# Rescheduled attention pipeline: earlier preparation lead, respaced turn-bank slots, later output turns, moved routing start

A Trainium2 kernel in raw Bass, reviewed for correctness before it was run.

## The reference

~~~python
import numpy as np
import jax
import jax.numpy as jnp
def _softmax(x, axis=-1):
    return jax.nn.softmax(x, axis=axis)
def _gelu(x):
    return jax.nn.gelu(x, approximate=True)
def _silu(x):
    return jax.nn.silu(x)
def _sigmoid(x):
    return jax.nn.sigmoid(x)
def _layernorm(x, axis=-1, eps=1e-05):
    m = jnp.mean(x, axis=axis, keepdims=True)
    v = jnp.var(x, axis=axis, keepdims=True)
    return (x - m) / jnp.sqrt(v + eps)
def _scatter_add(tgt, idx, src, axis=0):
    return tgt.at[idx].add(src)
def _segment_sum(src, seg, n):
    return jax.ops.segment_sum(src, seg, n)
kernel_name = 'mk_flamingo_gated_d1_seqx_r4_252ca5'
def setup_inputs(seed: int=0):
    np.random.seed(seed)
    _w = jnp.asarray
    def _rec_inputs():
        import jax
        import jax.numpy as jnp
        _rk = jax.random.key(seed)
        x = -0.0003929 + 0.9999 * jax.random.normal(jax.random.fold_in(_rk, 1), (16, 100, 512), jnp.float32)
        _lenS = 100 - jax.random.randint(jax.random.fold_in(_rk, 7), (16,), 0, max(1, 100 // 4) + 1, jnp.int32)
        _lenS2 = 361 - jax.random.randint(jax.random.fold_in(_rk, 8), (16,), 0, max(1, 361 // 4) + 1, jnp.int32)
        _ctx_2048P = jax.random.normal(jax.random.fold_in(_rk, 11), (16, 16, 512), jnp.float32)
        _ctx_2048c = jax.random.dirichlet(jax.random.fold_in(_rk, 511), 0.3 * jnp.ones((16,), jnp.float32), (16, 361))
        _ctx_2048t = jnp.einsum('bsk,bkd->bsd', _ctx_2048c, _ctx_2048P)
        _ctx_2048t = _ctx_2048t * jax.lax.rsqrt(jnp.mean(jnp.square(_ctx_2048t)) + 1e-12) * 0.953939
        ctx_2048 = -0.000514642 + 1.00011 * (_ctx_2048t + 0.3 * jax.random.normal(jax.random.fold_in(_rk, 611), (16, 361, 512), jnp.float32))
        _g = jax.random.normal(jax.random.fold_in(_rk, 9001), (2, 1), jnp.float32)
        _g = jnp.sign(_g) * jnp.maximum(jnp.abs(_g), 1.0) + (_g == 0) * 1.0
        g_xattn = _g[0]
        g_ffn = _g[1]
        return (x, ctx_2048, g_xattn, g_ffn)
    x, ctx_2048, g_xattn, g_ffn = _rec_inputs()
    def _L0_xattn_setup():
        import jax, jax.numpy as jnp
        import numpy as np
        DIM = 512
        NHEADS = 32
        HEAD_DIM = DIM // NHEADS
        EPS = 1e-06
        def _rmsnorm(t):
            return t * jax.lax.rsqrt(jnp.mean(t * t, axis=-1, keepdims=True) + EPS)
        key = jax.random.key(seed)
        kx, kc, kq, kk, kv = jax.random.split(key, 5)
        x = jax.random.normal(kx, (2, 1024, DIM), dtype=jnp.float32)
        context = jax.random.normal(kc, (2, 128, DIM), dtype=jnp.float32)
        std = 0.02
        Wq = jax.random.normal(kq, (DIM, DIM), dtype=jnp.float32) * std
        Wk = jax.random.normal(kk, (DIM, DIM), dtype=jnp.float32) * std
        Wv = jax.random.normal(kv, (DIM, DIM), dtype=jnp.float32) * std
        return {'x': x, 'context': context, 'Wq': Wq, 'Wk': Wk, 'Wv': Wv}
    _L0_xattn_all = _L0_xattn_setup()
    _L0_xattn_in = {k: v for k, v in _L0_xattn_all.items() if k in ('Wq', 'Wk', 'Wv')}
    del _L0_xattn_all
    def _L0_ffn_setup():
        import jax, jax.numpy as jnp
        import numpy as np
        B, S, D, F, E, K = (2, 512, 512, 1024, 8, 1)
        def _silu_mul(gu):
            g, u = jnp.split(gu, 2, axis=-1)
            return jax.nn.silu(g) * u
        def _moe_forward(hidden_states, router_w, w_gate_up, w_down, shared_gate_up, shared_down, top_k=K):
            b, s, d = hidden_states.shape
            x = hidden_states.reshape(-1, d)
            router_logits = x @ router_w.T
            topk_vals, topk_ids = jax.lax.top_k(router_logits, top_k)
            gate = jax.nn.sigmoid(topk_vals.astype(jnp.float32)).astype(x.dtype)
            xs = (x[:, None, :] * gate[:, :, None]).reshape(-1, d)
            ids_flat = topk_ids.reshape(-1)
            n_experts = w_gate_up.shape[0]
            def body(acc, inp):
                wg, wd, e = inp
                h = _silu_mul(xs @ wg)
                o = h @ wd
                mask = (ids_flat == e)[:, None]
                return (acc + jnp.where(mask, o, jnp.zeros((), o.dtype)), None)
            acc0 = jnp.zeros_like(xs)
            routed, _ = jax.lax.scan(body, acc0, (w_gate_up, w_down, jnp.arange(n_experts)))
            routed = routed.reshape(-1, top_k, d).sum(1)
            shared = _silu_mul(x @ shared_gate_up) @ shared_down
            return (routed + shared).reshape(b, s, d)
        key = jax.random.key(seed)
        ks = jax.random.split(key, 6)
        scale = 0.02
        return {'hidden_states': jax.random.normal(ks[0], (B, S, D), jnp.float32), 'router_w': jax.random.normal(ks[1], (E, D), jnp.float32) * scale, 'w_gate_up': jax.random.normal(ks[2], (E, D, 2 * F), jnp.float32) * scale, 'w_down': jax.random.normal(ks[3], (E, F, D), jnp.float32) * scale, 'shared_gate_up': jax.random.normal(ks[4], (D, 2 * F), jnp.float32) * scale, 'shared_down': jax.random.normal(ks[5], (F, D), jnp.float32) * scale}
    _L0_ffn_all = _L0_ffn_setup()
    _L0_ffn_in = {k: v for k, v in _L0_ffn_all.items() if k in ('router_w', 'w_gate_up', 'w_down', 'shared_gate_up', 'shared_down')}
    del _L0_ffn_all
    return {'x': x, 'ctx_2048': ctx_2048, 'g_xattn': g_xattn, 'g_ffn': g_ffn, 'L0_xattn_Wq': _L0_xattn_in['Wq'], 'L0_xattn_Wk': _L0_xattn_in['Wk'], 'L0_xattn_Wv': _L0_xattn_in['Wv'], 'L0_ffn_router_w': _L0_ffn_in['router_w'], 'L0_ffn_w_gate_up': _L0_ffn_in['w_gate_up'], 'L0_ffn_w_down': _L0_ffn_in['w_down'], 'L0_ffn_shared_gate_up': _L0_ffn_in['shared_gate_up'], 'L0_ffn_shared_down': _L0_ffn_in['shared_down']}
def reference(x, ctx_2048, g_xattn, g_ffn, L0_xattn_Wq, L0_xattn_Wk, L0_xattn_Wv, L0_ffn_router_w, L0_ffn_w_gate_up, L0_ffn_w_down, L0_ffn_shared_gate_up, L0_ffn_shared_down):
    import jax
    import jax.numpy as jnp
    def _L0_xattn_ref(x, context, Wq, Wk, Wv):
        import jax, jax.numpy as jnp
        import numpy as np
        DIM = 512
        NHEADS = 32
        HEAD_DIM = DIM // NHEADS
        EPS = 1e-06
        def _rmsnorm(t):
            return t * jax.lax.rsqrt(jnp.mean(t * t, axis=-1, keepdims=True) + EPS)
        b, n, _ = x.shape
        m = context.shape[1]
        q = x @ Wq.T
        k_raw = context @ Wk.T
        v_raw = context @ Wv.T
        q = q.reshape(b, n, NHEADS, HEAD_DIM).transpose(0, 2, 1, 3)
        kv = jnp.concatenate([k_raw, v_raw], axis=-1)
        kv = kv.reshape(b, m, NHEADS, HEAD_DIM, 2)
        k = kv[..., 0].transpose(0, 2, 1, 3)
        v = kv[..., 1].transpose(0, 2, 1, 3)
        q = _rmsnorm(q)
        k = _rmsnorm(k)
        scale = HEAD_DIM ** (-0.5)
        scores = jnp.einsum('bhnd,bhmd->bhnm', q, k) * scale
        attn = jax.nn.softmax(scores, axis=-1)
        out = jnp.einsum('bhnm,bhmd->bhnd', attn, v)
        return out.transpose(0, 2, 1, 3).reshape(b, n, NHEADS * HEAD_DIM)
    def _L0_ffn_ref(hidden_states, router_w, w_gate_up, w_down, shared_gate_up, shared_down):
        import jax, jax.numpy as jnp
        import numpy as np
        B, S, D, F, E, K = (2, 512, 512, 1024, 8, 1)
        def _silu_mul(gu):
            g, u = jnp.split(gu, 2, axis=-1)
            return jax.nn.silu(g) * u
        def _moe_forward(hidden_states, router_w, w_gate_up, w_down, shared_gate_up, shared_down, top_k=K):
            b, s, d = hidden_states.shape
            x = hidden_states.reshape(-1, d)
            router_logits = x @ router_w.T
            topk_vals, topk_ids = jax.lax.top_k(router_logits, top_k)
            gate = jax.nn.sigmoid(topk_vals.astype(jnp.float32)).astype(x.dtype)
            xs = (x[:, None, :] * gate[:, :, None]).reshape(-1, d)
            ids_flat = topk_ids.reshape(-1)
            n_experts = w_gate_up.shape[0]
            def body(acc, inp):
                wg, wd, e = inp
                h = _silu_mul(xs @ wg)
                o = h @ wd
                mask = (ids_flat == e)[:, None]
                return (acc + jnp.where(mask, o, jnp.zeros((), o.dtype)), None)
            acc0 = jnp.zeros_like(xs)
            routed, _ = jax.lax.scan(body, acc0, (w_gate_up, w_down, jnp.arange(n_experts)))
            routed = routed.reshape(-1, top_k, d).sum(1)
            shared = _silu_mul(x @ shared_gate_up) @ shared_down
            return (routed + shared).reshape(b, s, d)
        return _moe_forward(hidden_states, router_w, w_gate_up, w_down, shared_gate_up, shared_down)
    x = x + jnp.tanh(g_xattn[0]) * _L0_xattn_ref(_layernorm(x, axis=-1), ctx_2048, L0_xattn_Wq, L0_xattn_Wk, L0_xattn_Wv)
    x = x + jnp.tanh(g_ffn[0]) * _L0_ffn_ref(_layernorm(x, axis=-1), L0_ffn_router_w, L0_ffn_w_gate_up, L0_ffn_w_down, L0_ffn_shared_gate_up, L0_ffn_shared_down)
    return x
_drawn_inputs = setup_inputs
def setup_inputs(seed=0):
    import zlib
    import numpy as np
    out = dict(_drawn_inputs(seed))
    spreads = {}
    factors = {}
    for name, (base, spread) in spreads.items():
        noise = np.random.default_rng([zlib.crc32(name.encode()), seed]).standard_normal(out[name].shape)
        drawn = base * np.exp(spread * noise) if base else spread * noise
        out[name] = jnp.asarray(drawn.astype(out[name].dtype))
    for name, factor in factors.items():
        out[name] = (out[name] * factor).astype(out[name].dtype)
    return out
~~~

## The kernel before

This version passed the check below.

Parts that the change does not touch are left out, as marked.

~~~python
from contextlib import ExitStack
import concourse.bass as bass
from concourse import mybir
F32 = mybir.dt.float32
F32R = mybir.dt.float32r
F16 = mybir.dt.float16
I32 = mybir.dt.int32
U32 = mybir.dt.uint32
ALU = mybir.AluOpType
ACT = mybir.ActivationFunctionType
AX = mybir.AxisListType
MULT, ADD, SUB = ALU.mult, ALU.add, ALU.subtract
P = 128
LN_EPS = 1e-5
RMS_EPS = 1e-6
RSQRT_MAGIC = 0x5F3759DF
RSQRT_STEPS = 10
RMS_EVENTS = 1 + RSQRT_STEPS
HD = 16
GH = 4
HW = 2 * HD
LEAD = 18
PLACE = (0, 1, 3, 2)
TILE = (0, 1, 3, 2)
VALUE_AT = (0, 2, 5)
HEADS_AT = (1, 3, 6, 4)
PROJECTION_TILE = (0, 0, 1, 1, 3, 2, 2)
SRC_SLOTS = (-3, 0, 6, 13)
WEIGHT_SLOTS = (-7, 0, 1, 1, 12, 13)
RMS_SLOTS = (16, 19, 26)
RMS_TILES = (slice(0, 2), slice(3, 4), slice(2, 3))
RMS_OF = (0, 0, 2, 1)
PACK_SLOTS = (18, 19, 28, 21)
PACK_T_SLOTS = ((22,), (24,), (32,), (26, 27))
PACK_T_AT = (0, 1, 4, 2)
PV_SLOT = 3
OUT_SLOTS = (14, 28)
X_PARTS = ((0, 1), (1, 4), (4, 8), (8, 12), (12, 16))
X_SLOTS = (None, -14, 4, 28, 52)
ROUTE_SLOT = 364
X1_SLOT = 8
PAIR = ((0, 0), (0, 1), (1, 0))
CT = 4
FQ = 256
KF = FQ // P
NT = 2
TR = 112
SLOTS = NT * TR
ROUTE_V = 19
ROUTE_STEPS = 15
class Waits:
    def __init__(self, engine):
        self.engine, self.seen = engine, {}
    def wait_ge(self, sem, value):
        if value > self.seen.get(sem.name, 0):
            self.engine.wait_ge(sem, value)
            self.seen[sem.name] = value
class Kernel:
    pass
def carver(arena):
    offset = 0
    def carve(rows, shape, dt):
        nonlocal offset
        count = 1
        for n in shape:
            count *= n
        words = -(-count * mybir.dt.size(dt) // 4)
        view = arena[0:rows, offset:offset + words]
        offset += words
        assert offset <= arena.shape[1]
        if dt != arena.dtype:
            view = view.bitcast(dt)[:, 0:count]
        if len(shape) == 1:
            return view
        names = " ".join("abcd"[:len(shape)])
        return view.rearrange(f"p ({names}) -> p {names}", **dict(zip("abcd", shape)))
    return carve
def lay_out(k, nc, stack):
    def sem(name):
        return stack.enter_context(nc.semaphore(name))
    def sb(name, shape, dt, scope=stack):
        return scope.enter_context(nc.sbuf_tensor(name, shape, dt))
    k.bank = [stack.enter_context(nc.psum_tensor(f"bank{i}", [P, 512], F32)) for i in range(4)]
    k.score_banks = stack.enter_context(nc.psum_tensor("score_banks", [P, 4, 512], F32))
    k.bank += [k.score_banks[:, i, :] for i in range(4)]
    N, B, D, KD, H = k.N, k.B, k.D, k.KD, k.H
    k.ident32 = sb("ident32", [P, P], F32)
    k.ident16 = sb("ident16", [P, P], F16)
    k.gates = sb("gates", [P, 2], F32)
    k.x_all = sb("x_all", [N, B, D], F32)
    k.ln_raw = sb("ln_raw", [N, B, 6], F32)
    k.ln_mv = sb("ln_mv", [N, B, 2], F32)
    k.ln_var = sb("ln_var", [N, B], F32)
    k.ln_rstd = sb("ln_rstd", [N, B], F32)
    k.ln_tmp = sb("ln_tmp", [N, B], F32)
    arena_r = sb("arena_f32r", [P, 2 * 3 * KD * D + 2 * 2 * KD * P + 32], F32R)
    arena = sb("arena_f32", [P, 2 * KD * k.M + (1 + 1 + k.NMT + 1) * D], F32)
    carve_r, carve = carver(arena_r), carver(arena)
    scope = ExitStack()
    with scope:
        def buf(name, shape, dt):
            return sb(name, shape, dt, scope)
        k.wqT = [carve_r(P, [KD, D], F32R) for _ in range(2)]
        k.wkvT = [carve_r(P, [KD, 2, D], F32R) for _ in range(2)]
        k.ctx_raw = [carve(P, [KD, k.M], F32) for _ in range(2)]
        k.srcT = [[carve_r(P, [KD, P], F32R) for _ in range(2)] for _ in range(2)]
        k.xn = carve(N, [D], F32)
        k.square = carve(P, [D], F32)
        k.k_raw = carve(P, [k.NMT, D], F32)
        k.q_raw = carve(N, [D], F32)
        k.sumsq = [buf(f"sumsq{i}", [P, k.NMT + 1, H], F32) for i in range(2)]
        k.rms = [buf(f"rms{i}", [P, k.NMT + 1, H], F32) for i in range(2)]
        k.rms_tmp = buf("rms_tmp", [P, k.NMT + 1, H], F32)
        k.normed = [buf(f"normed{i}", [P, D], F32) for i in range(2)]
        k.k_pack = [buf(f"k_pack{t}", [P, H, HW], F16) for t in range(k.NMT)]
        k.q_pack = buf("q_pack", [N, 2, H, HW], F16)
        k.kT = [buf(f"kT{i}", [P, H // GH, k.NMT * P], F16) for i in range(2)]
        k.qT = [buf(f"qT{i}", [P, 2, H // GH, N], F16) for i in range(2)]
        k.w_stage = [buf(f"w_stage{i}", [P, KD, D], F32) for i in range(2)]
        k.values = [buf(f"values{i}", [P, k.NMT, H, HD + 1], F32) for i in range(3)]
        k.probs = [buf(f"probs{i}", [P, GH, GH, N], F32) for i in range(2)]
        k.outT = [buf(f"outT{i}", [P, 4, N], F32) for i in range(2)]
        k.heads_out = buf("heads_out", [N, H // 2, HD], F32)
        k.inv_sum = buf("inv_sum", [N, H], F32)
    E, CW, NCH, MS = k.E, k.CW, k.NCH, k.MAX_SWEEPS
    PART = KD * FQ
    carve_r, carve = carver(arena_r), carver(arena)
    def late(name, shape, dt):
        return sb(name, shape, dt)
    k.w_raw = [carve(P, [PART], F32) for _ in range(2)]
    k.w_split = [[[carve_r(P, [PART], F32R) for _ in range(2)] for _ in range(3)]]
    k.xnT = [[carve_r(P, [KD, CW], F32R) for _ in range(2)] for _ in range(2)]
    k.wrT = [carve_r(P, [KD, P], F32R) for _ in range(2)]
    k.rows = [carve(P, [D], F32) for _ in range(4)]
    k.logitsT = carve(E, [CW], F32)
    k.logits = carve(N, [CT, E], F32)
    k.top = carve(N, [CT, E], F32)
    k.top_index = carve(N, [CT, E], U32)
    k.expert = carve(N, [CT], F32)
    k.gate = carve(N, [CT], F32)
    k.gate_rstd = carve(N, [CT], F32)
    k.onehot = carve(N, [CT, E], F16)
    k.counted = carve(N, [2, E], F16)
    k.chunk_count = carve(N, [E], F32)
    k.place = carve(N, [CT, E], F32)
    k.slot_f = carve(N, [CT], F32)
    k.slot = carve(N, [B], I32)
    k.token_id = carve(N, [B], I32)
    k.columns = carve(N, [E], F32)
    k.list_base = carve(N, [E], F32)
    k.before = carve(N, [N], F16)
    k.ones16 = carve(N, [N], F16)
    k.sweep_edges = carve(1, [MS], F32)
    k.sweeps_f = carve(1, [2], F32)
    k.sweeps = carve(1, [1], I32)
    k.none_fill = carve(P, [E * k.CAP // P], I32)
    k.list_ids = carve(P, [E, NT], I32)
    k.w_raw += [late(f"w_raw{i}", [P, PART], F32) for i in range(2, 4)]
    k.xnT += [[late(f"xnT_{p}{c}", [P, KD, CW], F32R) for p in ("hi", "lo")] for c in range(2, NCH)]
    k.w_split += [[[late(f"w{n}{s}_{p}", [P, PART], F32R) for p in ("hi", "lo")]
                   for n in ("gate", "up", "down")] for s in range(1, 3)]
    k.hT = [[late("hT_hi0", [P, KF, CW], F32R), late("hT_lo0", [P, KF, CW], F32R)],
            [late("hT_hi1", [P, KF, CW], F32R), carve_r(P, [KF, CW], F32R)]]
    k.hidden = [carve(P, [CW], F32) for _ in range(2)]
    k.y_rows = [late(f"y_rows{i}", [P, D], F32) for i in range(NT)]
    lay_out_semaphores(k, sem)
def lay_out_semaphores(k, sem):
    k.x_in = [sem(f"x_in{i}") for i in range(len(X_PARTS))]
    k.ctx_in = [sem(f"ctx_in{i}") for i in ("_even", "_odd", "_rest")]
    k.weights_in = [sem(f"weights_in{i}") for i in range(4)]
    k.gates_in, k.router_in, k.lists_cleared, k.table_out, k.x2_out = (
        sem(n) for n in ("gates_in", "router_in", "lists_cleared", "table_out", "x2_out"))
    k.rows_out = [sem(f"rows_out{i}") for i in range(4)]
    k.gates_ready, k.ident32_made, k.ident16_made, k.constants_made = (
        sem(n) for n in ("gates_ready", "ident32_made", "ident16_made", "constants_made"))
    k.w_high, k.w_low = (sem(n) for n in ("w_high", "w_low"))
    k.ln_v, k.xn_made = (sem(n) for n in ("ln_v", "xn_made"))
    k.src_turned, k.src_high, k.src_low, k.projected = (
        sem(n) for n in ("src_turned", "src_high", "src_low", "projected"))
    k.v_copied, k.raw_copied, k.squared, k.summed = (
        sem(n) for n in ("v_copied", "raw_copied", "squared", "summed"))
    k.rms_v, k.scaled = (sem(n) for n in ("rms_v", "scaled"))
    k.pack_high, k.pack_low, k.pack_turned, k.kt_copied = (
        sem(n) for n in ("pack_high", "pack_low", "pack_turned", "kt_copied"))
    k.scored, k.exped, k.weighted, k.outs_cleared, k.outs_taken, k.out_turned, k.finish_v, k.x1_made = (
        sem(n) for n in ("scored", "exped", "weighted", "outs_cleared", "outs_taken", "out_turned",
                         "finish_v", "x1_made"))
    k.moe_constants, k.router_zero, k.router_turned, k.router_high, k.router_low = (
        sem(n) for n in ("moe_constants", "router_zero", "router_turned", "router_high", "router_low"))
    k.rt_normal, k.rt_turned, k.rt_high, k.rt_low, k.rt_small = (
        sem(n) for n in ("rt_normal", "rt_turned", "rt_high", "rt_low", "rt_small"))
    k.logits_made, k.logits_copied, k.logits_turned, k.gate_tanh, k.ranked, k.xs_made = (
        sem(n) for n in ("logits_made", "logits_copied", "logits_turned", "gate_tanh", "ranked", "xs_made"))
    k.counts_made, k.sweeps_v = (sem(n) for n in ("counts_made", "sweeps_v"))
    k.shared_down, k.x2_made, k.y_cleared = (sem(n) for n in ("shared_down", "x2_made", "y_cleared"))
    k.first = sweep_semaphores(sem, "first", it0=16, u0=4)
    k.again = sweep_semaphores(sem, "again", it0=0, u0=0)
class Sweep:
    pass
def sweep_semaphores(sem, name, it0, u0):
    r = Sweep()
    r.name, r.it0, r.u0 = name, it0, u0
    r.w_in = [sem(f"{name}_w_in{i}") for i in range(4)]
    r.w_high, r.w_low = sem(f"{name}_w_high"), sem(f"{name}_w_low")
    r.gu, r.silu, r.mult = sem(f"{name}_gu"), sem(f"{name}_silu"), sem(f"{name}_mult")
    r.h_high, r.h_low, r.routed_down = (sem(f"{name}_{n}") for n in ("h_high", "h_low", "routed_down"))
    r.ids_in = sem(f"{name}_ids_in")
    r.rows_in = [sem(f"{name}_rows_in{i}") for i in range(4)]
    r.xt_turned, r.xt_high, r.xt_low = (sem(f"{name}_{n}") for n in ("xt_turned", "xt_high", "xt_low"))
    r.residual_in = [sem(f"{name}_residual_in{i}") for i in range(NT)]
    r.y_added = sem(f"{name}_y_added")
    r.y_out = [sem(f"{name}_y_out{i}") for i in range(NT)]
    return r
def preparing(k, s):
    return [(b, s - prep_start(b)) for b in range(k.B) if -4 <= s - prep_start(b) < 40]
def prep_start(b):
    return 24 * (b - 2) + LEAD
def scoring(k, s):
    return [(b, s - 24 * b) for b in range(k.B) if 0 <= s - 24 * b < 40]
def unit_at(k, s):
    return (s // 24, s % 24 // 12, s % 12 // 4) if 0 <= s < 24 * k.B and s % 4 == 0 else None
def turn_order(k):
    order = []
    for s in range(k.first_slot, k.last_slot):
        for b, j in preparing(k, s):
            order += [("src", b)] if j == SRC_SLOTS[2] else []
            order += [("pack", b, t, half) for t in range(4) for half in range(len(PACK_T_SLOTS[t]))
                      if j == PACK_T_SLOTS[t][half]]
        for b, i in scoring(k, s):
            order += [("out", b, z) for z in range(2) if i == OUT_SLOTS[z]]
    return order, {name: n for n, name in enumerate(order)}
def projection_end(i):
    return (12 * i + 11) * 24 // 84
def taken_slot(i):
    return projection_end(i) + 1
def pe_attention(k):
    PE, w = k.PE, Waits(k.PE)
    for s in range(k.first_slot, k.last_slot):
        if unit_at(k, s + 1):
            pe_scores(k, PE, w, s + 1)
        for b, j in preparing(k, s):
            if j == SRC_SLOTS[2]:
                pe_turn_source(k, PE, w, b)
            for n in range(84):
                if n * 24 // 84 == j:
                    pe_project(k, PE, w, b, n)
            for t in range(4):
                for half in range(len(PACK_T_SLOTS[t])):
                    if j == PACK_T_SLOTS[t][half]:
                        pe_turn_pack(k, PE, w, b, t, half)
        for b, i in scoring(k, s):
            for z in range(2):
                if i == OUT_SLOTS[z]:
                    pe_turn_outputs(k, PE, w, b, z)
            for u in range(6):
                if i == 4 * u + PV_SLOT:
                    pe_weighted_values(k, PE, w, b, u // 3, u % 3)
        if s == ROUTE_SLOT - 1:
            pe_turn_router(k, PE, w)
        if 0 <= s - ROUTE_SLOT < ROUTE_STEPS:
            pe_route(k, PE, w, 0, s - ROUTE_SLOT)
    return w
def wait_turn_bank(k, w, name):
    place = k.turn_place[name]
    if place:
        kind, *at = k.turn_names[place - 1]
        if kind == "src":
            w.wait_ge(k.src_low, 4 * at[0] + 3)
        elif kind == "out":
            w.wait_ge(k.finish_v, 4 * at[0] + 2 * at[1] + 2)
        else:
            w.wait_ge(k.kt_copied, 5 * at[0] + PACK_T_AT[at[1]] + at[2] + 1)
def pe_turn_source(k, PE, w, b):
    w.wait_ge(k.ident32_made, 2)
    w.wait_ge(k.xn_made, b + 1)
    wait_turn_bank(k, w, ("src", b))
    bank = k.bank[0]
    for j in range(k.KD):
        turned = PE.transpose(bank[:, P * j:P * j + k.N], k.xn[:, P * j:P * j + P], k.ident32[0:k.N, 0:k.N])
    turned.then_inc(k.src_turned, 1)
def pe_project(k, PE, w, b, n):
    i, m = divmod(n, 12)
    t = PROJECTION_TILE[i]
    rows, j, (a, c) = k.rows_of(t), m // 3, PAIR[m % 3]
    place = 7 * b + i
    bank = k.bank[2 + (place + 1) % 2]
    kind = 2 if t == k.NMT else 0 if i in VALUE_AT else 1
    weight = k.wqT[c][:, j] if kind == 2 else k.wkvT[c][:, j, 1 - kind, :]
    w.wait_ge(k.w_low, 2 * kind + j // 2 + 1)
    if m == 0:
        w.wait_ge(k.src_low, 4 * b + PLACE[t] + 1)
        if place >= 2:
            b_, i_ = divmod(place - 2, 7)
            if i_ in VALUE_AT:
                w.wait_ge(k.v_copied, 3 * b_ + VALUE_AT.index(i_) + 1)
            else:
                w.wait_ge(k.squared, 4 * b_ + PLACE[HEADS_AT.index(i_)] + 1)
    product = PE.matmul(bank[0:rows, :], k.srcT[PLACE[t] % 2][a][:, j, 0:rows], weight, start=(m == 0), stop=(m == 11))
    if m == 11:
        product.then_inc(k.projected, 1)
def pe_turn_pack(k, PE, w, b, t, half):
    w.wait_ge(k.ident16_made, 1)
    rows, pack = (P, k.k_pack[t]) if t < k.NMT else (k.N, k.q_pack)
    w.wait_ge(k.pack_low, 4 * b + PLACE[t] + 1)
    wait_turn_bank(k, w, ("pack", b, t, half))
    blocks = k.H // GH
    heads = (pack[:] if t < k.NMT else pack[:, half]).rearrange("p (a g) c -> p a (g c)", g=GH)
    for a in range(blocks):
        turned = PE.transpose(turned_pack(k)[:, a, 0:rows], heads[0:rows, a, :], k.ident16[0:rows, 0:rows])
    turned.then_inc(k.pack_turned, 1)
def turned_pack(k):
    return k.bank[0][:].bitcast(F16).rearrange("p (a r) -> p a r", a=k.H // GH)
def pe_scores(k, PE, w, s):
    b, z, t = unit_at(k, s)
    n = s // 4
    w.wait_ge(k.kt_copied, 5 * b + (5 if t == k.NMT - 1 else 4))
    w.wait_ge(k.exped, n)
    for r in range(GH):
        block = GH * z + r
        for part in range(2):
            for j in range(GH):
                rows = slice(HW * j, HW * j + HW)
                product = PE.matmul(k.score_banks[:, j, k.N * r:k.N * r + k.N],
                                    k.kT[b % 2][rows, block, P * t:P * t + P], k.qT[b % 2][rows, part, block, :],
                                    start=(part == 0), stop=(part == 1))
    product.then_inc(k.scored, 1)
def pe_weighted_values(k, PE, w, b, z, t):
    n = 6 * b + 3 * z + t
    m = k.rows_of(t)
    w.wait_ge(k.outs_cleared, 1)
    w.wait_ge(k.v_copied, 3 * b + t + 1)
    w.wait_ge(k.exped, n + 1)
    w.wait_ge(k.outs_taken, 2 * b + z)
    for r in range(GH):
        for j in range(GH):
            product = PE.matmul(k.bank[1][HW * j:HW * j + HD + 1, k.N * r:k.N * r + k.N],
                                k.values[b % 3][0:m, t, 16 * z + GH * r + j, :], k.probs[n % 2][0:m, j, r, :],
                                start=(t == 0 and r == 0), stop=(t == k.NMT - 1 and r == GH - 1),
                                skip_group_check=True)
    product.then_inc(k.weighted, 1)
def pe_turn_outputs(k, PE, w, b, z):
    w.wait_ge(k.outs_taken, 2 * b + z + 1)
    wait_turn_bank(k, w, ("out", b, z))
    bank = k.bank[0]
    for j in range(4):
        turned = PE.transpose(bank[0:k.N, P * j:P * j + P], k.outT[z][:, j, :], k.ident32[:])
    turned.then_inc(k.out_turned, 1)
def act_attention(k):
    A, w = k.A, Waits(k.A)
    for i, g in enumerate((k.g_xattn, k.g_ffn)):
        A.dma_start(k.gates[:, i:i + 1], g.rearrange("(a n) -> a n", a=1).to_broadcast([P, 1])).then_inc(k.gates_in, 16)
    for s in range(k.first_slot, k.last_slot):
        for n in (n for n, at in enumerate(WEIGHT_SLOTS) if prep_start(0) + at == s):
            act_weight_high(k, A, w, n)
        if s == -13:
            w.wait_ge(k.constants_made, k.n_constants)
        if unit_at(k, s):
            act_exp(k, A, w, s)
        if s == -13:
            w.wait_ge(k.gates_in, 32)
            A.activation(k.gates[:], k.gates[:], ACT.Tanh).then_inc(k.gates_ready, 1)
        for b, j in preparing(k, s):
            for p in range(4):
                if j == SRC_SLOTS[p] + 1:
                    act_source_high(k, A, w, b, TILE[p])
            for n in range(7):
                if j == taken_slot(n):
                    if n in VALUE_AT:
                        act_copy_values(k, A, w, b, PROJECTION_TILE[n])
                    else:
                        act_take_heads(k, A, w, b, PROJECTION_TILE[n])
            for t in range(4):
                if j == PACK_SLOTS[t] + 1:
                    act_pack_high(k, A, w, b, t)
                for half in range(len(PACK_T_SLOTS[t])):
                    if j == PACK_T_SLOTS[t][half] + 1:
                        act_copy_pack(k, A, w, b, t, half)
        for b, i in scoring(k, s):
            for z in range(2):
                if i == 12 * z + 8 + PV_SLOT + 1:
                    act_take_outputs(k, A, w, b, z)
        if s == ROUTE_SLOT - 1:
            act_router_high(k, A, w)
        if 0 <= s - ROUTE_SLOT < ROUTE_STEPS:
            act_route(k, A, w, 0, s - ROUTE_SLOT)
        if 0 <= s - ROUTE_SLOT - ROUTE_STEPS < 2:
            act_part_high(k, k.first, A, w, s - ROUTE_SLOT - ROUTE_STEPS)
    return w
def weight_views(k, n):
    kind, half = divmod(n, 2)
    j = slice(2 * half, 2 * half + 2)
    split = [t[:, j, :] for t in k.wqT] if kind == 2 else [t[:, j, 1 - kind, :] for t in k.wkvT]
    return k.w_stage[kind % 2][:, j, :], *split
def act_weight_high(k, A, w, n):
    src, high, _ = weight_views(k, n)
    w.wait_ge(k.weights_in[n % 4], 16 * (n // 4 + 1))
    A.activation(high, src, ACT.Copy).then_inc(k.w_high, 1)
def source_views(k, b, t):
    rows = k.rows_of(t)
    if t < k.NMT:
        src = k.ctx_raw[b % 2][:, :, P * t:P * t + rows]
    else:
        src = k.bank[0][:].rearrange("p (k r) -> p k r", k=k.KD)[:, :, 0:rows]
    return src, *(s[:, :, 0:rows] for s in k.srcT[PLACE[t] % 2])
def act_source_high(k, A, w, b, t):
    src, high, _ = source_views(k, b, t)
    n = 4 * b + PLACE[t]
    if t < k.NMT:
        w.wait_ge(k.ctx_in[b % 2], 16 * (b // 2 + 1))
        w.wait_ge(k.ctx_in[2], 16 if b or t else 0)
    else:
        w.wait_ge(k.src_turned, b + 1)
    if n >= 2:
        w.wait_ge(k.projected, 7 * ((n - 2) // 4) + HEADS_AT[TILE[(n - 2) % 4]] + 1)
    A.activation(high, src, ACT.Copy).then_inc(k.src_high, 1)
def projection_bank(k, b, i):
    return k.bank[2 + (7 * b + i + 1) % 2]
def act_take_heads(k, A, w, b, t):
    i = HEADS_AT[t]
    rows = k.rows_of(t)
    dst = k.k_raw[0:rows, t, :] if t < k.NMT else k.q_raw
    psum = projection_bank(k, b, i)[0:rows, :]
    n = 4 * b + PLACE[t]
    w.wait_ge(k.projected, 7 * b + i + 1)
    w.wait_ge(k.scaled, n - 3)
    A.activation(dst, psum, ACT.Copy).then_inc(k.raw_copied, 1)
    w.wait_ge(k.summed, n)
    A.activation(k.square[0:rows, :], psum, ACT.Square).then_inc(k.squared, 1)
def act_copy_values(k, A, w, b, t):
    m = k.rows_of(t)
    psum = projection_bank(k, b, VALUE_AT[t])[0:m, :].rearrange("p (h d) -> p h d", d=HD)
    w.wait_ge(k.projected, 7 * b + VALUE_AT[t] + 1)
    w.wait_ge(k.weighted, 6 * (b - 2))
    A.activation(k.values[b % 3][0:m, t, :, 0:HD], psum, ACT.Copy).then_inc(k.v_copied, 1)
def pack_views(k, t):
    if t < k.NMT:
        pack = k.k_pack[t]
        return k.rows_of(t), k.k_raw[:, t, :], pack[:].unsqueeze(2)[:, :, :, 0:HD], pack[:, :, HD:HW]
    pack = k.q_pack[:, 0].rearrange("p h (s d) -> p h s d", s=2)
    return k.N, k.q_raw, pack, k.q_pack[:, 1, :, 0:HD]
def normed_view(k, t):
    return k.normed[PLACE[t] % 2][0:k.rows_of(t), :].rearrange("p (h d) -> p h d", d=HD)
def act_pack_high(k, A, w, b, t):
    rows, _, high, _ = pack_views(k, t)
    w.wait_ge(k.scaled, 4 * b + PLACE[t] + 1)
    w.wait_ge(k.pack_turned, 5 * (b - 1) + PACK_T_AT[t] + len(PACK_T_SLOTS[t]))
    src = normed_view(k, t).unsqueeze(2)
    A.activation(high[0:rows], src if t < k.NMT else src.to_broadcast([rows, k.H, 2, HD]), ACT.Copy).then_inc(k.pack_high, 1)
def act_copy_pack(k, A, w, b, t, half):
    psum = turned_pack(k)
    w.wait_ge(k.pack_turned, 5 * b + PACK_T_AT[t] + half + 1)
    w.wait_ge(k.scored, 6 * (b - 1))
    if t < k.NMT:
        dst = k.kT[b % 2][:, :, P * t:P * t + P]
    else:
        dst, psum = k.qT[b % 2][:, half], psum[:, :, 0:k.N]
    A.activation(dst.bitcast(F32), psum.bitcast(F32), ACT.Copy).then_inc(k.kt_copied, 1)
def act_exp(k, A, w, s):
    n = s // 4
    w.wait_ge(k.scored, n + 1)
    w.wait_ge(k.weighted, n - 1)
    A.activation(k.probs[n % 2][:], k.score_banks[:, :, 0:GH * k.N].rearrange("p j (r n) -> p j r n", r=GH),
                 ACT.Exp, scale=float(HD) ** -0.5).then_inc(k.exped, 1)
def act_take_outputs(k, A, w, b, z):
    w.wait_ge(k.weighted, 6 * b + 3 * z + 3)
    w.wait_ge(k.out_turned, 2 * b + z - 1)
    A.activation(k.outT[z][:], k.bank[1][:, 0:4 * k.N].rearrange("p (r n) -> p r n", r=4), ACT.Copy).then_inc(k.outs_taken, 1)
def dve_attention(k):
    V, w = k.V, Waits(k.V)
    V.memset(k.bank[1][:, 0:GH * k.N], 0.0).then_inc(k.outs_cleared, 1)
    for s in range(k.first_slot, k.last_slot):
        for n in (n for n, at in enumerate(WEIGHT_SLOTS) if prep_start(0) + at == s):
            dve_weight_low(k, V, w, n)
        if s == prep_start(0) + 2:
            w.wait_ge(k.constants_made, 2)
            w.wait_ge(k.ident32_made, 2)
            V.tensor_copy(k.ident16[:], k.ident32[:]).then_inc(k.ident16_made, 1)
        if s == -13:
            w.wait_ge(k.constants_made, k.n_constants)
        for c in range(len(X_PARTS)):
            if c:
                dve_layer_norm(k, V, w, 0, c, s - X_SLOTS[c])
            elif s == k.first_slot:
                for step in range(CT + 2):
                    dve_layer_norm(k, V, w, 0, 0, step)
        for b, j in preparing(k, s):
            for p in range(4):
                if j == SRC_SLOTS[p] + 2:
                    dve_source_low(k, V, w, b, TILE[p])
            if j == SRC_SLOTS[2] - 2:
                dve_normalise_x(k, V, w, b)
            for n in range(7):
                if j == taken_slot(n) + 1 and n not in VALUE_AT:
                    dve_sum_squares(k, V, w, b, PROJECTION_TILE[n])
            for g in range(3):
                if j == RMS_SLOTS[g]:
                    dve_rms(k, V, w, b, g)
            for t in range(4):
                if j == PACK_SLOTS[t]:
                    dve_scale(k, V, w, b, t)
        for b, i in scoring(k, s):
            for z in range(2):
                dve_finish(k, V, w, b, z, i - OUT_SLOTS[z] - 1)
        for c in range(4):
            dve_layer_norm(k, V, w, 1, c, s - 96 * (c + 1) - X1_SLOT)
        if s == ROUTE_SLOT - 2:
            dve_router_zero(k, V, w)
        if s == ROUTE_SLOT - 1:
            dve_router_low(k, V, w)
        if 0 <= s - ROUTE_SLOT < ROUTE_STEPS:
            dve_route(k, V, w, 0, s - ROUTE_SLOT)
        if 0 <= s - ROUTE_SLOT - ROUTE_STEPS < 2:
            dve_part_low(k, k.first, V, w, s - ROUTE_SLOT - ROUTE_STEPS)
    return w
def rsqrt_step(engine, y, t, x, i):
    if i == 0:
        return engine.tensor_scalar(y.bitcast(I32), x.bitcast(I32), -0.5, float(RSQRT_MAGIC), MULT, ADD)
    if i % 3 == 1:
        return engine.scalar_tensor_tensor(out=t, in0=y, scalar=-0.5, in1=y, op0=MULT, op1=MULT)
    if i % 3 == 2:
        return engine.tensor_tensor(t, t, x, MULT)
    return engine.scalar_tensor_tensor(out=y, in0=t, scalar=1.5, in1=y, op0=ADD, op1=MULT)
def dve_weight_low(k, V, w, n):
    src, high, low = weight_views(k, n)
    w.wait_ge(k.w_high, n + 1)
    V.tensor_tensor(low, src, high.bitcast(F32), SUB).then_inc(k.w_low, 1)
def ln_part(x1, c):
    return (CT * c, CT * c + CT) if x1 else X_PARTS[c]
def ln_done(x1, c):
    done = 0
    for at in [(0, i) for i in range(len(X_PARTS))] + [(1, i) for i in range(4)]:
        first, end = ln_part(*at)
        done += 2 * (end - first) + 1 + RSQRT_STEPS
        if at == (x1, c):
            return done
def dve_layer_norm(k, V, w, x1, c, step):
    first, end = ln_part(x1, c)
    before = ln_done(x1, c) - 1 - RSQRT_STEPS
    if 0 <= step < end - first:
        if x1:
            w.wait_ge(k.x1_made, 2 * end)
        else:
            w.wait_ge(k.x_in[c], 16)
        V.bn_stats(k.ln_raw[:, first + step, :], k.x_all[:, first + step, :]).then_inc(k.ln_v, 1)
    part = slice(first, end)
    if step == CT:
        w.wait_ge(k.ln_v, before - (end - first))
        for b in range(first, end):
            V.bn_aggr(k.ln_mv[:, b, :], k.ln_raw[:, b, :]).then_inc(k.ln_v, 1)
        w.wait_ge(k.ln_v, before)
        V.tensor_scalar(k.ln_var[:, part], k.ln_mv[:, part, 1], LN_EPS, None, ADD).then_inc(k.ln_v, 1)
    if step == CT + 1:
        for i in range(RSQRT_STEPS):
            w.wait_ge(k.ln_v, before + 1 + i)
            rsqrt_step(V, k.ln_rstd[:, part], k.ln_tmp[:, part], k.ln_var[:, part], i).then_inc(k.ln_v, 1)
def dve_source_low(k, V, w, b, t):
    src, high, low = source_views(k, b, t)
    w.wait_ge(k.src_high, 4 * b + PLACE[t] + 1)
    V.tensor_tensor(low, src, high.bitcast(F32), SUB).then_inc(k.src_low, 1)
def dve_normalise_x(k, V, w, b):
    w.wait_ge(k.ln_v, ln_done(0, [c for c, (first, end) in enumerate(X_PARTS) if first <= b < end][0]))
    w.wait_ge(k.src_turned, b)
    V.tensor_scalar(k.xn, k.x_all[:, b, :], k.ln_mv[:, b, 0:1], k.ln_rstd[:, b:b + 1], SUB, MULT).then_inc(k.xn_made, 1)
def dve_sum_squares(k, V, w, b, t):
    rows = k.rows_of(t)
    w.wait_ge(k.squared, 4 * b + PLACE[t] + 1)
    if b >= 2:
        w.wait_ge(k.rms_v, 3 * RMS_EVENTS * (b - 1))
    V.tensor_reduce(k.sumsq[b % 2][0:rows, t, :], k.square[0:rows, :].rearrange("p (h d) -> p h d", d=HD),
                    AX.X, ADD).then_inc(k.summed, 1)
def dve_rms(k, V, w, b, g):
    tiles = RMS_TILES[g]
    s, root, tmp = (t[:, tiles, :] for t in (k.sumsq[b % 2], k.rms[b % 2], k.rms_tmp))
    before = RMS_EVENTS * (3 * b + g)
    w.wait_ge(k.summed, 4 * b + 2 + g)
    V.tensor_scalar(s, s, 1.0 / HD, RMS_EPS, MULT, ADD).then_inc(k.rms_v, 1)
    w.wait_ge(k.scaled, 4 * (b - 2) + 2 + g)
    for step in range(RSQRT_STEPS):
        w.wait_ge(k.rms_v, before + step + 1)
        rsqrt_step(V, root, tmp, s, step).then_inc(k.rms_v, 1)
def dve_scale(k, V, w, b, t):
    rows, src, _, _ = pack_views(k, t)
    n = 4 * b + PLACE[t]
    w.wait_ge(k.rms_v, RMS_EVENTS * (3 * b + RMS_OF[t] + 1))
    w.wait_ge(k.raw_copied, n + 1)
    w.wait_ge(k.pack_low, n - 1)
    V.tensor_tensor(normed_view(k, t), src[0:rows].rearrange("p (h d) -> p h d", d=HD),
                    k.rms[b % 2][0:rows, t, :].unsqueeze(2).to_broadcast([rows, k.H, HD]), MULT).then_inc(k.scaled, 1)
def pack_low(k, engine, t):
    rows, _, high, low = pack_views(k, t)
    return engine.tensor_tensor(low[0:rows], normed_view(k, t), high[0:rows, :, 0, :], SUB)
def dve_finish(k, V, w, b, z, step):
    n = 2 * b + z
    heads = slice(16 * z, 16 * z + 16)
    turned = k.bank[0][0:k.N, :].rearrange("n (h c) -> n h c", c=32)
    o = k.heads_out[:]
    xb = k.x_all[:, b, :].rearrange("p (h d) -> p h d", d=HD)[:, heads, :]
    if step == 0:
        w.wait_ge(k.out_turned, n + 1)
        V.reciprocal(k.inv_sum[:, heads], turned[:, :, HD]).then_inc(k.finish_v, 1)
        w.wait_ge(k.finish_v, 2 * n + 1)
        w.wait_ge(k.x1_made, n)
        V.tensor_tensor(o, turned[:, :, 0:HD], k.inv_sum[:, heads].unsqueeze(2).to_broadcast([k.N, 16, HD]),
                        MULT).then_inc(k.finish_v, 1)
    if step == 1:
        w.wait_ge(k.gates_ready, 1)
        w.wait_ge(k.finish_v, 2 * n + 2)
        V.scalar_tensor_tensor(out=xb, in0=o, scalar=k.gates[0:k.N, 0:1], in1=xb, op0=MULT, op1=ADD).then_inc(k.x1_made, 1)
def pool_attention(k):
# ... lines 610 to 621 left out
    for s in range(k.first_slot, k.last_slot):
        for b, j in preparing(k, s):
            for t in range(4):
                if j == PACK_SLOTS[t] + 2:
                    w.wait_ge(k.pack_high, 4 * b + PLACE[t] + 1)
                    pack_low(k, G, t).then_inc(k.pack_low, 1)
        if s == ROUTE_SLOT - 3:
            pool_moe_constants(k, G, w)
        if 0 <= s - ROUTE_SLOT < ROUTE_STEPS:
            pool_route(k, G, w, 0, s - ROUTE_SLOT)
    return w
def route_bank(k, place):
# ... lines 634 to 1206 left out
def build_program(nc, x, ctxT, g_xattn, g_ffn, w_q, w_k, w_v, w_router, w_gate_up, w_down,
# ... lines 1208 to 1217 left out
    k.rows_of = lambda t: min(P, k.M - P * t) if t < k.NMT else k.N
    k.first_slot, k.last_slot = prep_start(0) - 8, 24 * k.B + 18
    k.turn_names, k.turn_place = turn_order(k)
    k.n_constants, k.n_moe_constants = 3 + 2 + 4, 12
# ... lines 1222 to 1225 left out
    k.gated_rows = nc.dram_tensor("gated_rows", (k.T, k.D), F32).ap()
    k.x2_rows = nc.dram_tensor("x2_rows", (k.T, k.D), F32).ap()
    k.out_rows = out.rearrange("b n d -> (b n) d")
    k.lists = nc.dram_tensor("expert_lists", (k.E * k.CAP, 1), I32).ap()
# ... lines 1230 to 1292 left out
_INS = ["x", "ctx_2048", "g_xattn", "g_ffn", "L0_xattn_Wq", "L0_xattn_Wk", "L0_xattn_Wv",
        "L0_ffn_router_w", "L0_ffn_w_gate_up", "L0_ffn_w_down", "L0_ffn_shared_gate_up",
        "L0_ffn_shared_down"]
def kernel(**inputs):
# ... lines 1297 to 1307 left out
    for name in _INS:
        arrays[name] = np.ascontiguousarray(laid_out.get(name, inputs[name]))
        args.append(nc.dram_tensor(name, arrays[name].shape, mybir.dt.from_np(arrays[name].dtype),
                                   kind="ExternalInput").ap())
    out = nc.dram_tensor("out", arrays["x"].shape, F32, kind="ExternalOutput").ap()
# ... lines 1313 to 1316 left out
~~~

## The change

The change re-times the software pipeline that prepares, scores and finishes each batch. Preparation starts three slots earlier. The eight users of the shared transpose bank (source turn, five pack turns, two output turns) are spread three slots apart by delaying output turns until after a batch's scoring, except for the last batch. Layer-norm, constant-wait and routing slots move to match, so that the tensor engine waits less on the drains of that bank.

~~~diff
--- before.py
+++ after.py
@@ -18,28 +18,26 @@
 RMS_EVENTS = 1 + RSQRT_STEPS
 HD = 16
 GH = 4
 HW = 2 * HD
-LEAD = 18
+LEAD = 15
 PLACE = (0, 1, 3, 2)
 TILE = (0, 1, 3, 2)
 VALUE_AT = (0, 2, 5)
 HEADS_AT = (1, 3, 6, 4)
 PROJECTION_TILE = (0, 0, 1, 1, 3, 2, 2)
-SRC_SLOTS = (-3, 0, 6, 13)
+SRC_SLOTS = (-3, 0, 9, 13)
 WEIGHT_SLOTS = (-7, 0, 1, 1, 12, 13)
-RMS_SLOTS = (16, 19, 26)
+RMS_SLOTS = (16, 19, 27)
 RMS_TILES = (slice(0, 2), slice(3, 4), slice(2, 3))
 RMS_OF = (0, 0, 2, 1)
-PACK_SLOTS = (18, 19, 28, 21)
-PACK_T_SLOTS = ((22,), (24,), (32,), (26, 27))
+PACK_SLOTS = (18, 20, 31, 22)
+PACK_T_SLOTS = ((21,), (24,), (36,), (27, 30))
 PACK_T_AT = (0, 1, 4, 2)
 PV_SLOT = 3
-OUT_SLOTS = (14, 28)
 X_PARTS = ((0, 1), (1, 4), (4, 8), (8, 12), (12, 16))
 X_SLOTS = (None, -14, 4, 28, 52)
-ROUTE_SLOT = 364
-X1_SLOT = 8
+ROUTE_SLOT = 361
 PAIR = ((0, 0), (0, 1), (1, 0))
 CT = 4
 FQ = 256
 KF = FQ // P
@@ -214,8 +212,10 @@
 def preparing(k, s):
     return [(b, s - prep_start(b)) for b in range(k.B) if -4 <= s - prep_start(b) < 40]
 def prep_start(b):
     return 24 * (b - 2) + LEAD
+def out_slots(k, b):
+    return (30, 33) if b + 1 < k.B else (14, 27)
 def scoring(k, s):
     return [(b, s - 24 * b) for b in range(k.B) if 0 <= s - 24 * b < 40]
 def unit_at(k, s):
     return (s // 24, s % 24 // 12, s % 12 // 4) if 0 <= s < 24 * k.B and s % 4 == 0 else None
@@ -226,9 +226,9 @@
             order += [("src", b)] if j == SRC_SLOTS[2] else []
             order += [("pack", b, t, half) for t in range(4) for half in range(len(PACK_T_SLOTS[t]))
                       if j == PACK_T_SLOTS[t][half]]
         for b, i in scoring(k, s):
-            order += [("out", b, z) for z in range(2) if i == OUT_SLOTS[z]]
+            order += [("out", b, z) for z in range(2) if i == out_slots(k, b)[z]]
     return order, {name: n for n, name in enumerate(order)}
 def projection_end(i):
     return (12 * i + 11) * 24 // 84
 def taken_slot(i):
@@ -249,9 +249,9 @@
                     if j == PACK_T_SLOTS[t][half]:
                         pe_turn_pack(k, PE, w, b, t, half)
         for b, i in scoring(k, s):
             for z in range(2):
-                if i == OUT_SLOTS[z]:
+                if i == out_slots(k, b)[z]:
                     pe_turn_outputs(k, PE, w, b, z)
             for u in range(6):
                 if i == 4 * u + PV_SLOT:
                     pe_weighted_values(k, PE, w, b, u // 3, u % 3)
@@ -351,13 +351,13 @@
         A.dma_start(k.gates[:, i:i + 1], g.rearrange("(a n) -> a n", a=1).to_broadcast([P, 1])).then_inc(k.gates_in, 16)
     for s in range(k.first_slot, k.last_slot):
         for n in (n for n, at in enumerate(WEIGHT_SLOTS) if prep_start(0) + at == s):
             act_weight_high(k, A, w, n)
-        if s == -13:
+        if s == prep_start(0) + 16:
             w.wait_ge(k.constants_made, k.n_constants)
         if unit_at(k, s):
             act_exp(k, A, w, s)
-        if s == -13:
+        if s == prep_start(0) + 16:
             w.wait_ge(k.gates_in, 32)
             A.activation(k.gates[:], k.gates[:], ACT.Tanh).then_inc(k.gates_ready, 1)
         for b, j in preparing(k, s):
             for p in range(4):
@@ -474,9 +474,9 @@
         if s == prep_start(0) + 2:
             w.wait_ge(k.constants_made, 2)
             w.wait_ge(k.ident32_made, 2)
             V.tensor_copy(k.ident16[:], k.ident32[:]).then_inc(k.ident16_made, 1)
-        if s == -13:
+        if s == prep_start(0) + 16:
             w.wait_ge(k.constants_made, k.n_constants)
         for c in range(len(X_PARTS)):
             if c:
                 dve_layer_norm(k, V, w, 0, c, s - X_SLOTS[c])
@@ -499,11 +499,11 @@
                 if j == PACK_SLOTS[t]:
                     dve_scale(k, V, w, b, t)
         for b, i in scoring(k, s):
             for z in range(2):
-                dve_finish(k, V, w, b, z, i - OUT_SLOTS[z] - 1)
+                dve_finish(k, V, w, b, z, i - out_slots(k, b)[z] - 1)
         for c in range(4):
-            dve_layer_norm(k, V, w, 1, c, s - 96 * (c + 1) - X1_SLOT)
+            dve_layer_norm(k, V, w, 1, c, s - 96 * (c + 1) - (12 if c < 3 else 6))
         if s == ROUTE_SLOT - 2:
             dve_router_zero(k, V, w)
         if s == ROUTE_SLOT - 1:
             dve_router_low(k, V, w)
~~~

## The check

The check is the build for the chip, then a run in the instruction-level simulator with its race detector on. The run must end, and the outputs must be finite and agree with the reference within bounds. The ways it can end:

A. it passes
B. a data race: two accesses to the same memory (SBUF, PSUM or DRAM) that nothing orders, a PSUM bank conflict among them
C. a semaphore race: a wait that different increments can meet, or an increment or clear that is not ordered with a wait and can change what the wait sees
D. deadlock or hang: instructions wait on each other for ever, whether the build finds the cycle, the simulator stops, or the run times out
E. NaN or inf turns up in an output or on the way
F. wrong values: finite, but they differ from the reference by more than the check allows
G. a read of memory that was never written or still holds another tile's data, or an access out of bounds
H. the build refuses the kernel: no space, an operand or instruction that the hardware rules do not allow, or a check of the builder such as low-precision accumulation
I. the chip stops the program with an error

## The review, before the run

Notation: `j` is the slot relative to `prep_start(b) = 24(b-2)+15`. N=100, B=16, three context tiles.

**Bank 0, the turn bank.** Steady use, modulo 24, is: src 0, pack t2 3, out0 6, out1 9, t0 12, t1 15, q0 18, q1 21.
- `turn_order` walks the same loops as `pe_attention` and uses the same `out_slots`, so `turn_place` matches issue order.
- Each drain falls before the next turn. Src at j=9 is drained by `src_low` at 11, and the next turn is at 12. Packs drain one slot after the turn. Outs drain in `dve_finish` one slot after.
- Tail: t2(15) 363, out(14) 366 and 369, out(15) 374 and 387. This is still monotone.
- `kt_copied` order 0,1,2,3,4 matches j=22,25,28,31,37.

**Scores.** Unit 0 is issued at 24b-1 and needs `5*b+4` copies; the fourth is at 24b-2. The t=2 unit is issued at 24b+7; its copy is at 24b+4. `kT`/`qT` reuse is guarded by `scored >= 6*(b-1)`.

**Packs.**
- Scale at 18,20,22,31, high at 19,21,23,32, low at 20,22,24,33 and turns at 21,24,27/30,36 all follow place order.
- `normed` reuse (`pack_low, n-1`) and pack reuse (`pack_turned`) point to earlier slots.
- RMS at 27 follows the tile-2 sum at 25.

**Source and projections.** The query turn stays at the same absolute slot, since the lead is -3 and the source slot +3. `xn` is made at j=7. `src_low` at 11 precedes projection 4, which starts at 13. `srcT` and banks 2/3 keep their waits.

**outT and heads_out.** `outT[0]` is taken at i=12 and the previous batch's turn is at i=6. `outT[1]` is taken at 24 against 9. The last batch takes at 12 and 24 and turns at 14 and 27.

**x1 layer norm.** Batch 3 finishes at 72+35=107 and the first `bn_stats` is at 108; the pattern repeats at 203/204 and 299/300. The last chunk is 389/390 and ends at 395, below `last_slot` 402. DVE never waits on its own later instruction.

**Constants wait.** Slot -13 would now be j=20, after the tile-3 sum at 18. The new `prep_start(0) + 16` comes before it. The ACT and DVE waits are no later in j than before.

**Arena reuse and routing (least trusted).** Late buffers alias attention buffers.
- DVE: `dve_router_zero` at 359 still follows its last `k_raw` read, the t2 scale at 358.
- PE and ACT: router work now precedes the last pack turn (363) and copy (364). Projections ended at 350 and their banks were drained at 351. Routing cannot sensibly use bank 0, because `wait_turn_bank` would not see it.
- Pool: `pool_moe_constants` moves from 361 to 358, while the last `pack_low` stays at 360. It used to follow a wait on `pack_high` 64; now program order gives only 63.
- If `MAX_SWEEPS` is 8 and `CAP` is 1792, `none_fill` spans arena words 4831–4943, and `k_raw` tile 2 starts at 4936. The fill would then race the ACT copy at 351 and the DVE read at 358, unless the function waits itself.
- Its body is not shown. It receives `w`, and an explicit `scaled >= 4*B` wait is the natural guard for this aliasing. Such a wait cannot cycle: the last scale needs only `pack_low` 62, issued at pool slot 349. A wait on `kt_copied` 80 would deadlock, but the buffers it writes give no reason for one.

**Other checks.** No shape, dtype or arithmetic order changes, so numerics stay the same. No visible use of the removed `OUT_SLOTS` or `X1_SLOT` remains. Every j stays below 40. Each affected counter keeps one incrementing engine.

Everything visible closes. The residual risk is the hidden pool guard and other hidden routing waits.

A 0.70, B 0.15, C 0.02, D 0.07, E 0.01, F 0.02, G 0.01, H 0.02, I 0.00

Forecast: A

## The result

The version passed the check. It also gave the right result on a Trainium2 chip.

## An earlier try

An earlier version of this change failed with a data race:

~~~text
RaceCondition: Single-core race (core 0)
WRITE(k_pack0) without proper synchronization with prior op WRITE(k_pack0) which is Pool instruction #13, but this WRITE is only synchronized with Pool instructions through #9.
Prior Instruction I-321 :  PL Memset wait:S[src_low]>=2 out=[dt.float32@k_pack0_set:[[512, 128], [1, 512]]] mode=Const constant=0  update:S[constants_made]++1
Current Instruction I-791 : ACT Activation wait:S[scaled]>=1 out=[dt.float16@k_pack0_set:[[1024, 128], [32, 32], [1, 16]]] in=[dt.float32@normed0_set:[[512, 128], [1, 512]], 0, 1, 0] func=ActivationFunctionType.Copy  update:S[pack_high]++1
~~~

From that version to this one:

~~~diff
--- before.py
+++ after.py
@@ -346,23 +346,23 @@
         turned = PE.transpose(bank[0:k.N, P * j:P * j + P], k.outT[z][:, j, :], k.ident32[:])
     turned.then_inc(k.out_turned, 1)
 def act_attention(k):
     A, w = k.A, Waits(k.A)
     for i, g in enumerate((k.g_xattn, k.g_ffn)):
         A.dma_start(k.gates[:, i:i + 1], g.rearrange("(a n) -> a n", a=1).to_broadcast([P, 1])).then_inc(k.gates_in, 16)
     for s in range(k.first_slot, k.last_slot):
         for n in (n for n, at in enumerate(WEIGHT_SLOTS) if prep_start(0) + at == s):
             act_weight_high(k, A, w, n)
-        if s == -13:
+        if s == prep_start(0) + 16:
             w.wait_ge(k.constants_made, k.n_constants)
         if unit_at(k, s):
             act_exp(k, A, w, s)
-        if s == -13:
+        if s == prep_start(0) + 16:
             w.wait_ge(k.gates_in, 32)
             A.activation(k.gates[:], k.gates[:], ACT.Tanh).then_inc(k.gates_ready, 1)
         for b, j in preparing(k, s):
             for p in range(4):
                 if j == SRC_SLOTS[p] + 1:
                     act_source_high(k, A, w, b, TILE[p])
             for n in range(7):
                 if j == taken_slot(n):
                     if n in VALUE_AT:
@@ -469,19 +469,19 @@
     V, w = k.V, Waits(k.V)
     V.memset(k.bank[1][:, 0:GH * k.N], 0.0).then_inc(k.outs_cleared, 1)
     for s in range(k.first_slot, k.last_slot):
         for n in (n for n, at in enumerate(WEIGHT_SLOTS) if prep_start(0) + at == s):
             dve_weight_low(k, V, w, n)
         if s == prep_start(0) + 2:
             w.wait_ge(k.constants_made, 2)
             w.wait_ge(k.ident32_made, 2)
             V.tensor_copy(k.ident16[:], k.ident32[:]).then_inc(k.ident16_made, 1)
-        if s == -13:
+        if s == prep_start(0) + 16:
             w.wait_ge(k.constants_made, k.n_constants)
         for c in range(len(X_PARTS)):
             if c:
                 dve_layer_norm(k, V, w, 0, c, s - X_SLOTS[c])
             elif s == k.first_slot:
                 for step in range(CT + 2):
                     dve_layer_norm(k, V, w, 0, 0, step)
         for b, j in preparing(k, s):
             for p in range(4):
~~~

## Which parts matter

Each of these was run through the same check:

- the change without its part at lines 22 to 22 (from `LEAD = 18`) of the kernel before: deadlocked ("DeadlockException: Deadlock detected! / simulate(): machine quiescent with 73 timeline(s) still parked — deadlock: /   core 0 I-2872: parked on SemWait { wait: SyncWait { sync_type: semaphore, id: 135, ant_name: Some("squared"), wait_mode: sem_ge_imm, wait_value: Some(5), wait_reg: None }, receive_overhead_ns: 7 }")

## Why

**Lead against the first score.** This place has little slack, and a run decides it.
- On PE, slot `s` begins with `pe_scores(k, PE, w, s + 1)`. Batch 0's first unit is therefore issued at the top of slot -1, behind `w.wait_ge(k.kt_copied, 5 * b + (5 if t == k.NMT - 1 else 4))`, which is 4.
- Copies 1 to 4 are tile 0, tile 1 and the two query halves.
- With `LEAD = 15`, `prep_start(0)` is -33. The last query half is turned at j=30, slot -3, and copied by ACT in slot -2. All four copies precede the wait.
- With `LEAD = 18`, `prep_start(0)` is -30 and that turn falls in slot 0. In PE's code order the waiter (slot -1) comes first and the turn it needs (slot 0) comes later on the same engine. The count stops at 3.
- ACT then parks in slot 0 in `act_exp`, on `scored` 1. Its `act_take_heads` for batch 1, tile 0 is at j=7, slot 1, so that `squared` increment never comes.
- DVE reaches `dve_sum_squares` for batch 1, tile 0 at j=8, slot 2, which waits for 4*1+0+1 = 5. That matches the printed wait on `squared`. The message names no engine, but PE's own wait for 5 lies in slot 4, which it never reaches. The printed wait is a consequence of the stall, not its cause.

**Constants wait.** The earlier try shows the race at an ACT write.
- It kept `s == -13`, which was j=17 under the old lead and is j=20 under the new one. `act_pack_high` for tile 0 is at j=19, so ACT wrote `k_pack0` on a wait for `scaled` 1 while Pool's Memset of the same tensor was unordered.
- `s == prep_start(0) + 16` is three slots before that write and follows the lead.
- It cannot move to any earlier slot freely. The Memset waits for `src_low` 2, which DVE makes at j=2. If the awaited constants include that Memset, a full wait on DVE ahead of j=2 would wait on its own later increment (not run).
- The DVE wait moved in the same edit. It too now comes ahead of that write, through `dve_scale` at j=18 and `scaled`, and no run separates the two moves.

**Turn bank 0.** `turn_order`, `pe_attention` and `dve_attention` all call `out_slots`, so `wait_turn_bank` names the turn that really came before. In steady state the eight turns are three slots apart, and each drain falls one or two slots after its turn. If the slots were changed in only one of `turn_order` and `pe_attention` so that their orders differed, the wait would be tied to the wrong predecessor (not run).

**x1 and its layer norm.** `dve_finish` ends batch 3 at 72+33+2 = 107. The first `bn_stats` is at 96+12 = 108 and waits for `x1_made` 8. The old offset 8 gives slot 104, where DVE would wait on its own instruction three slots later (not run). The last chunk starts at 390, after 389, and ends at 395, below `last_slot` 402.

**`outT` reuse.** ACT refills half 0 at i=12 and half 1 at i=24, behind `out_turned >= 2b+z-1`. The previous batch's turns are at i=6 and i=9 of the same batch period.

**Not settled.** Routing now starts at 361, before the last pack turn (363) and copy (364). Pool's late constants move to 358, before the last `pack_low` at 360. The race detector found nothing, so what ran is either ordered or does not overlap, but the lines that would show which are left out. No run isolates the `ROUTE_SLOT`, `RMS_SLOTS` or pack re-spacing.

## On a chip

The chip run gave the right result. It does not show whether the new spacing saves time, since no timing is shown. The Trainium skill's PSUM page says colliding reads near the edge of the overlap can return wrong data without the error, so on that page one good run is weaker evidence about bank 0 than the semaphore waits in the code.

## The review in hindsight

The forecast was right. The deciding step was "Unit 0 is issued at 24b-1 and needs `5*b+4` copies; the fourth is at 24b-2". That one-slot margin is what the `LEAD = 18` run destroys: the fourth copy then moves to 24b+1, behind the wait.

The constants paragraph also saw that the fixed slot -13 had become j=20. The access it cited was not the one later reported, though. It cited the tile-3 sum at 18, which does precede j=20, while the earlier try failed on `act_pack_high` of tile 0 at j=19 writing `k_pack0`. The review had listed that activation under Packs ("high at 19,21,23,32") but did not set it against the fixed slot by name; its line "The ACT and DVE waits are no later in j than before" does cover it.

The layer-norm line, "DVE never waits on its own later instruction", was backed by 107 against 108. The routing paragraph worked out an overlap from guessed sizes, so it could support doubt but no conclusion. The review marked it as the least trusted place and kept the forecast.

## What to carry to other kernels

When a pipeline's lead changes, recompute every slot written as an absolute number: a wait pinned to a fixed slot can slide past the access it protected, as the constants wait did. For each wait, trace the increments it needs, through other engines too, back to any instruction on the waiting engine itself; if the wait cannot be met without one that comes later in that engine's order, it is a deadlock, however well the counts agree. In a deadlock report, trace the printed wait back to its holder, because the wait shown may be several steps downstream.
